# A change to a kernel

A Trainium2 kernel in Tile for eight cores. Each change is traced through the code before it is run; then its result is given, and at the end why.

## The inputs

From the reference program:

~~~python
kernel_name = 'mk_vit_tower_d1_tok_img1024_r4_73d1cf'
~~~

The reference program's inputs, by name, type and shape, before any split over the cores:

~~~text
x: bfloat16 [16, 3, 256, 256]
L0_tok_scharr: bfloat16 [2, 1, 3, 3]
L0_attn_w_qkv: bfloat16 [3072, 256]
L0_attn_w_out: bfloat16 [256, 1024]
L0_ffn_sim_matrix: bfloat16 [256, 16]
L0_ffn_gates: bfloat16 [16]
L0_ffn_q_proj: bfloat16 [16, 256, 128]
L0_ffn_k_proj: bfloat16 [16, 256, 128]
L0_ffn_v_proj: bfloat16 [16, 256, 128]
L0_ffn_o_proj: bfloat16 [16, 128, 256]
~~~

## The kernel

This version passes the check below. Parts that the changes do not touch are left out, as marked.

~~~python
import math
import ml_dtypes
import numpy as np
import concourse.bass as bass
import concourse.tile as tile
from concourse import mybir
BF = mybir.dt.bfloat16
F32 = mybir.dt.float32
I32 = mybir.dt.int32
F32R = mybir.dt.float32r
A = mybir.AluOpType
AF = mybir.ActivationFunctionType
AX = mybir.AxisListType.X
PSUM = bass.MemoryType.PSUM
NI = 2
BIAS = {"": -7.7, "a00": 43.4, "a01": 89.4, "a02": 28.8, "a03": 30.8, "a10": -19.6, "a11": -38.5, "a13": -18.7, "band1": 23.0, "c01": 1.0, "c1": -11.1, "c10": 24.1, "c11": 3.6, "conv0": 6.5, "gd0": 39.6, "gd1": -4.4, "if0": 10.4, "if1": -1.2, "k0": 2.3, "k1": 3.9, "ln0": -2.4, "ln1": -68.8, "o00": 1.8, "o01": -12.7, "o11": -18.2, "op0": 45.2, "op1": -0.5, "p00": -30.7, "p01": -2.4, "p02": -16.0, "p11": 16.6, "p12": -6.4, "p13": -12.9, "q0": 41.8, "q1": -12.7, "r0": 1.0, "r1": -11.2, "rc": -65.0, "s01": 3.1, "s10": 16.7, "s11": -38.1, "v0": -5.2, "v0_": 12.0, "v1": -15.2, "wo": -2.8, "wt0": -16.8, "wt1": -17.8, "z0": 0.1, "z1": 15.0}
SLACK = {("Pool", "DVE"): 0.36, ("DVE", "Pool"): 4.09, ("DVE", "ACT"): 7.67, ("ACT", "DVE"): 4.61}
GRAY = (0.2989, 0.587, 0.114)
def input_shard_spec():
    return {"x": (("core_a", "core_b", "hbm"), None, None, None)}
def _tables():
    p = np.arange(128)
# ... lines 23 to 36 left out
class Buf:
    def __init__(self, kind=None, tile=None, mk=None, avail=0.0):
        self.kind, self.tile, self.mk, self.avail = kind, tile, mk, avail
        self.hist, self.slot, self.users = [], None, []
    def __call__(self):
        return self.tile
class Op:
    __slots__ = ("alts", "eng", "dur", "fn", "deps", "new", "tag", "pri", "left", "fin", "start", "uses", "succ", "avail", "idx", "own")
    def hold(self, b):
        b.users.append(self)
        self.uses.append(b)
        return self
class Sched:
    LAT = {"same": 0.09, "cross": 0.22}
    def __init__(self):
        self.ops = []
        self.tag = ""
    def op(self, eng, dur, fn, r=(), w=()):
        o = Op()
        o.own = self
        o.alts = eng if isinstance(eng, list) else [(eng, dur)]
        o.fn, o.tag = fn, self.tag
        o.deps, o.new, o.uses, o.succ, o.avail, o.idx = set(), [], [], [], 0.0, len(self.ops)
        for wr, lst in ((False, r), (True, w)):
            for x in lst:
                b, key = x if isinstance(x, tuple) else (x, None)
                o.avail = max(o.avail, b.avail)
                for p, k2, w2 in b.hist:
                    if (wr or w2) and (key is None or k2 is None or key == k2) and p is not o and p.own is self:
                        o.deps.add(p)
                b.hist.append((o, key, wr))
                if o not in b.users:
                    b.users.append(o)
                if b not in o.uses:
                    o.uses.append(b)
        self.ops.append(o)
        return o
    def gap(self, a, eng):
        if a.eng == eng:
            return 0.0 if eng == "PE" else self.LAT["same"]
        return self.LAT["cross"]
    def run(self, slots, engines, bias, slack):
        for o in self.ops:
            o.succ, o.eng = [], None
        for o in self.ops:
            for d in o.deps:
                d.succ.append(o)
            for b in o.uses:
                b.slot = None
        for o in reversed(self.ops):
            e, t = o.alts[0]
            o.pri = t + max([x.pri + (self.LAT["cross"] if e != x.alts[0][0] else 0.0 if e == "PE" else self.LAT["same"]) for x in o.succ], default=0.0)
            o.left, o.fin = len(o.deps), None
        for o in self.ops:
            o.pri += bias.get(o.tag, 0.0)
# ... lines 92 to 94 left out
        def push(o):
            for e, d in o.alts:
                ready[e].append((max([o.avail] + [p.fin + self.gap(p, e) for p in o.deps]), d, o))
        for o in self.ops:
            if not o.left:
                push(o)
        free, order, pend = dict(engines), [], {}
        def slots_for(o):
            got, t = [], 0.0
            for b in o.uses:
                if b.kind is None or b.slot is not None:
                    continue
                best = None
                for s in slots[b.kind]:
                    if owner[s] is None and s not in got and (best is None or freed[s] < freed[best]):
                        best = s
                if best is None:
                    return None, 0.0
                got.append(best)
                t = max(t, freed[best])
            return got, t
        strict = True
        while len(order) < len(self.ops):
            best = None
            for e, cand in ready.items():
                lst = []
                for t, d, o in cand:
                    if best is not None and max(t, free[e]) >= best[0]:
                        continue
                    got, ts = slots_for(o)
                    if got is None:
                        continue
                    st = max(t, ts, free[e])
                    if strict and len(o.alts) > 1 and any(st + d > max(free[e2], t, ts) + d2 + slack.get((e, e2), 0.0) for e2, d2 in o.alts if e2 != e):
                        continue
                    lst.append((st, o, got, d))
                if not lst:
                    continue
                t0 = min(x[0] for x in lst)
                t, o, got, d = max((x for x in lst if x[0] <= t0 + 1e-9), key=lambda x: x[1].pri)
                if best is None or t < best[0]:
                    best = (t, o, got, d, e)
            if best is None and strict:
                strict = False
                continue
            assert best is not None, "no op can start"
            strict = True
            t, o, got, d, e = best
            for e2, _ in o.alts:
                ready[e2] = [x for x in ready[e2] if x[2] is not o]
            o.eng, o.dur, o.start, o.fin = e, d, t, t + d
            free[e] = o.fin
            order.append(o)
            o.new = [b for b in o.uses if b.kind is not None and b.slot is None]
            for b, s in zip(o.new, got):
                b.slot, owner[s] = s, b
                pend[b] = len(b.users)
            for b in o.uses:
                if b.kind is not None:
                    pend[b] -= 1
                    if not pend[b]:
                        owner[b.slot] = None
                        freed[b.slot] = max(u.fin for u in b.users) + self.LAT["cross"]
            for x in o.succ:
                x.left -= 1
                if not x.left:
                    push(x)
        self.order = order
        return max(o.fin for o in order)
def kernel(tc, ins, outs):
    nc = tc.nc
# ... lines 166 to 174 left out
    with (
        tc.tile_pool(name="const", bufs=1) as cp,
        tc.tile_pool(name="work", bufs=1) as wp,
        tc.tile_pool(name="small", bufs=2) as sp,
        tc.tile_pool(name="psum", bufs=1, space=PSUM) as pp,
    ):
        ectx = tc.tile_pool(name="early", bufs=1)
        ep = ectx.__enter__()
        late = {}
        D = Sched()
        op = D.op
        def K(tile, avail=0.0):
            return Buf(tile=tile, avail=avail)
        def bank(shape, dtype=F32, kind="G"):
            n = 1
            for s in shape[1:]:
                n *= s
            def mk(slot):
                t = pp.tile([128, 512 if dtype != BF else 1024], dtype, name=slot)
                v = t[0:shape[0], 0:n]
                if len(shape) == 3:
                    v = v.rearrange("p (a b) -> p a b", a=shape[1])
                elif len(shape) == 4:
                    v = v.rearrange("p (a b c) -> p a b c", a=shape[1], b=shape[2])
                return v
            return Buf(kind, mk=mk)
        def sb(kind, shape, dtype=BF, pool=None):
            def mk(slot):
                return (pool() if pool else wp).tile(shape, dtype, name=slot)
            return Buf(kind, mk=mk)
        def small(shape, dtype=F32):
            nsm[0] += 1
            name = f"sm{nsm[0]}"
            return Buf(tile=cp.tile(shape, dtype, name=name))
        nsm = [0]
        warm = ep.tile([128, 512], BF, name="warm")
        wj = cp.tile([128, 1], F32, name="wj")
        xin = [K(ep.tile([128, 2, 3, 256], BF, name=f"x{i}"), (4.0, 11.1)[i]) for i in range(NI)]
        def loadx(i, r):
            nc.sync.dma_start(out=xin[i]()[:, r, :, :], in_=x_d[i, :, r * 128:(r + 1) * 128, :].rearrange("c p w -> p c w"))
        sch = K(cp.tile([128, 18], BF, name="sch"), 2.5)
        diag = K(cp.tile([128, 518], BF, name="diag"), 2.5)
# ... lines 217 to 220 left out
        sim = K(cp.tile([128, 2, 16], BF, name="sim"), 4.2)
        nc.sync.dma_start(out=sim()[:], in_=sim_d[:, :].rearrange("(p a) e -> p a e", a=2))
        gts = K(cp.tile([128, 16], BF, name="gts"), 4.2)
        nc.sync.dma_start(out=gts()[:], in_=gates_d[:].partition_broadcast(128))
        idb = diag()[:, 390:518]
        wnat = [K(ep.tile([128, 8, 256], BF, name=f"wnat{q}"), 5.9 + 1.6 * q) for q in range(3)]
        for q in range(3):
            nc.sync.dma_start(out=wnat[q]()[:], in_=wqkv_d[q * 1024:(q + 1) * 1024, :].rearrange("(b p) c -> p b c", p=128))
        rope = K(cp.tile([128, 3, 256], BF, name="rope"), 9.7)
        nc.sync.dma_start(out=rope()[:].rearrange("p a b -> p (a b)"), in_=rope_t[:, :])
        mask = K(cp.tile([128, 320], BF, name="mask"), 10.0)
# ... lines 232 to 234 left out
        wonat = K(ep.tile([128, 2, 1024], BF, name="wonat"), 12.7)
        nc.sync.dma_start(out=wonat()[:], in_=wout_d[:, :].rearrange("(b p) c -> p b c", p=128))
        mw = []
        for k, nm in enumerate(("q", "k", "v")):
            t = K(cp.tile([128, 16, 2, 128], BF, name=f"mw{nm}"), 15.9 + 3.2 * k)
            nc.sync.dma_start(out=t()[:].rearrange("p e a h -> p e (a h)"), in_=ins[f"L0_ffn_{nm}_proj"][:, :, :].rearrange("e (p a) h -> p e (a h)", a=2))
            mw.append(t)
        ow = K(cp.tile([128, 16, 256], BF, name="ow"), 25.5)
        nc.sync.dma_start(out=ow()[:], in_=ins["L0_ffn_o_proj"][:, :, :].rearrange("e h c -> h e c"))
        every = [cp.tile([128, 8, 256], BF, name=f"ev{k}") for k in range(4)]
        ov = out[:, :, :].rearrange("(s i) (t p) c -> i t p s c", i=NI, p=128)
        cctx = tc.collective(replica_groups=[list(range(8))], shared_outs=[e[:] for e in every], sems=4)
        cc_ = cctx.__enter__()
        engines = {mybir.EngineType.PE, mybir.EngineType.Activation, mybir.EngineType.DVE, mybir.EngineType.Pool}
        region = tc.manual_schedule(engines=engines)
        region.__enter__()
        nc.gpsimd.memset(warm[:], 0.0)
        nc.scalar.activation(out=wj[:], in_=warm[:, 0:1], func=AF.Exp)
        wps = pp.tile([128, 512], F32, name="b7")
        for _ in range(14):
            nc.tensor.matmul(wps[:], lhsT=warm[:, 0:128], rhs=warm[:], start=True, stop=True)
        mh = K(cp.tile([128, 16], F32, name="mh"))
        nc.gpsimd.memset(mh()[:], -0.5)
        zbs = []
        for o in range(2):
            zb = K(ep.tile([128, 3, 384], F32R, name=f"zb{o}"))
            nc.gpsimd.memset(zb()[:, :, 0:127].bitcast(F32), 0.0)
            nc.gpsimd.memset(zb()[:, :, 257:384].bitcast(F32), 0.0)
            zbs.append(zb)
        grays = []
        for i in range(NI):
            g = K(ep.tile([128, 2, 258], F32R, name=f"gray{i}"))
            nc.gpsimd.memset(g()[:, :, 0:1].bitcast(F32), 0.0)
            nc.gpsimd.memset(g()[:, :, 257:258].bitcast(F32), 0.0)
            grays.append(g)
        idf = K(cp.tile([128, 128], F32, name="idf"))
        nc.gpsimd.tensor_copy(idf()[:], idb)
        onesf = K(cp.tile([128, 128], F32, name="onesf"))
        nc.gpsimd.memset(onesf()[:], 1.0)
        ptile = {}
        for b in range(4):
            t = cp.tile([128, 2, 384], BF, name=f"pt{b}")
            nc.gpsimd.memset(t[:, :, 320:384], 0.0)
            ptile[f"pt{b}"] = t
        vt = []
        for i in range(NI):
            t = K(cp.tile([128, 2, 16, 65], BF, name=f"vt{i}"))
            nc.gpsimd.memset(t()[:, :, :, 64:65], 1.0)
            vt.append(t)
        V, S_, G_ = nc.vector, nc.scalar, nc.gpsimd
        def CP(n, bf_src=False, dve=None):
            return [("ACT", 0.05 + 0.000836 * n), ("DVE", 0.065 + (0.00052 if bf_src else 0.00104) * n)]
        def TT(n):
            return [("DVE", 0.068 + 0.00052 * n), ("Pool", 0.03 + 0.002 * n)]
        ENG = {"ACT": nc.scalar, "DVE": nc.vector, "Pool": nc.gpsimd}
        def CPY(e, dst, src):
            return nc.scalar.copy(dst, src) if e == "ACT" else nc.vector.tensor_copy(dst, src)
        def act_t(n):
            return 0.05 + 0.000836 * n
        def mm_t(n):
            return 0.000513 * n
        s18 = small([128, 18])
        op("DVE", 0.08, lambda _e: V.tensor_scalar(out=s18()[:], in0=sch()[:], scalar1=0.5, scalar2=None, op0=A.mult), [sch], [s18])
        def bands(o):
            D.tag = f"band{o}"
            for dx in range(3):
                t1, t2 = sb("bt1", [128, 130], F32, lambda: ep), sb("bt2", [128, 130], F32, lambda: ep)
                sc = [s18()[:, o * 9 + dy * 3 + dx:o * 9 + dy * 3 + dx + 1] for dy in range(3)]
                op("ACT", 0.295, lambda _e, t1=t1, sc=sc: S_.activation(out=t1()[:], in_=diag()[:, 0:130], func=AF.Copy, scale=sc[0]), [diag, s18], [t1])
                op("DVE", 0.265, lambda _e, t1=t1, t2=t2, sc=sc: V.scalar_tensor_tensor(out=t2()[:], in0=diag()[:, 130:260], scalar=sc[1], in1=t1()[:], op0=A.mult, op1=A.add), [diag, s18, t1], [t2])
                op("DVE", 0.265, lambda _e, t2=t2, sc=sc, dx=dx: V.scalar_tensor_tensor(out=zbs[o]()[:, dx, 127:257], in0=diag()[:, 260:390], scalar=sc[2], in1=t2()[:], op0=A.mult, op1=A.add), [diag, s18, t2], [(zbs[o], dx)])
        snr = K(cp.tile([128, 2, 16], F32R, name="snr"))
        sig = K(cp.tile([128, 16], F32, name="sig"))
        def router_consts():
            D.tag = "rc"
            simq, csx, csr, cd, sg, sg1 = small([128, 2, 16]), small([16, 1]), small([16, 1]), small([16, 16]), small([128, 16]), small([128, 16])
            cs, cb = bank([16, 1]), bank([128, 16])
            op("DVE", 0.1, lambda _e: V.tensor_tensor(out=simq()[:], in0=sim()[:], in1=sim()[:], op=A.mult), [sim], [simq])
            def f(_e):
                for cc in range(2):
                    nc.tensor.matmul(cs()[:], lhsT=simq()[:, cc, :], rhs=onesf()[:, 0:1], start=cc == 0, stop=cc == 1)
            op("PE", 0.2, f, [simq, onesf], [cs])
            op("DVE", 0.08, lambda _e: V.tensor_scalar(out=csx()[:], in0=cs()[:], scalar1=1e-24, scalar2=None, op0=A.max), [cs], [csx])
            op("Pool", 0.5, lambda _e: G_.tensor_tensor(out=csr()[:], in0=csx()[:], in1=mh()[0:16, 0:1], op=A.pow), [csx], [csr])
            op("DVE", 0.08, lambda _e: V.tensor_scalar(out=cd()[:], in0=idf()[0:16, 0:16], scalar1=csr()[:], scalar2=None, op0=A.mult), [csr, idf], [cd])
            op("PE", 0.15, lambda _e: nc.tensor.matmul(cb()[:], lhsT=onesf()[0:16, :], rhs=cd()[:], start=True, stop=True), [cd], [cb])
            op("DVE", 0.12, lambda _e: V.tensor_tensor(out=snr()[:], in0=sim()[:], in1=cb()[:].unsqueeze(1).to_broadcast([128, 2, 16]), op=A.mult), [cb, sim], [snr])
            op("ACT", 0.11, lambda _e: S_.activation(out=sg()[:], in_=gts()[:], func=AF.Exp, scale=-1.0), [gts], [sg])
            op("DVE", 0.08, lambda _e: V.tensor_scalar(out=sg1()[:], in0=sg()[:], scalar1=1.0, scalar2=None, op0=A.add), [sg], [sg1])
            op("DVE", 0.17, lambda _e: V.reciprocal(out=sig()[:], in_=sg1()[:]), [sg1], [sig])
        early_ops = []
        def gray(i):
            D.tag = f"gray{i}"
            xi, g = xin[i], grays[i]
            g0, g1 = sb("gg", [128, 2, 256], F32, lambda: ep), sb("gg", [128, 2, 256], F32, lambda: ep)
            op("ACT", 0.52, lambda _e: S_.mul(g0()[:], xi()[:, :, 0, :], GRAY[0]), [xi], [g0])
            op("DVE", 0.6, lambda _e: V.scalar_tensor_tensor(out=g1()[:], in0=xi()[:, :, 1, :], scalar=GRAY[1], in1=g0()[:], op0=A.mult, op1=A.add), [xi, g0], [g1])
            early_ops.append(op("DVE", 0.6, lambda _e: V.scalar_tensor_tensor(out=g()[:, :, 1:257], in0=xi()[:, :, 2, :], scalar=GRAY[2], in1=g1()[:], op0=A.mult, op1=A.add), [xi, g1], [g]))
        hs = [K(cp.tile([128, 2, 256], F32, name=f"h{i}")) for i in range(NI)]
        def conv(i):
            D.tag = f"conv{i}"
            g = grays[i]
            abs_ = []
            for o in range(2):
                e = bank([128, 2, 256], kind="S" if i == 0 else "G")
                def f1(_e, o=o, e=e):
                    for dx in range(3):
                        nc.tensor.matmul(e()[:, :, :], lhsT=zbs[o]()[:, dx, 128:256], rhs=g()[:, :, dx:dx + 256], start=dx == 0, stop=False)
                def f2(_e, o=o, e=e):
                    for dx in range(3):
                        nc.tensor.matmul(e()[:, 0, :], lhsT=zbs[o]()[:, dx, 0:128], rhs=g()[:, 1, dx:dx + 256], start=False, stop=False)
                        nc.tensor.matmul(e()[:, 1, :], lhsT=zbs[o]()[:, dx, 256:384], rhs=g()[:, 0, dx:dx + 256], start=False, stop=dx == 2)
                op("PE", mm_t(1536), f1, [zbs[o], g], [e])
                op("PE", mm_t(1536), f2, [zbs[o], g], [e])
                ab = sb("ab", [128, 2, 256], F32, lambda: ep)
                op("ACT", 0.478, lambda _e, e=e, ab=ab: S_.activation(out=ab()[:], in_=e()[:, :, :], func=AF.Abs), [e], [ab])
                abs_.append(ab)
            early_ops.append(op("DVE", 0.602, lambda _e: V.tensor_tensor(out=hs[i]()[:], in0=abs_[0]()[:], in1=abs_[1]()[:], op=A.add), abs_, [hs[i]]))
        def stats(h, mv):
            for r in range(2):
                st = small([128, 6])
                op("DVE", 0.335, lambda _e, r=r, st=st: V.bn_stats(out=st()[:], in_=h()[:, r, :]), [(h, r)], [st])
                op("DVE", 0.075, lambda _e, r=r, st=st: V.bn_aggr(out=mv()[:, r, :], in_=st()[:]), [st], [(mv, r)])
        xTs = [K(cp.tile([128, 2, 256], BF, name=f"xT{i}")) for i in range(NI)]
        def ln1(i):
            D.tag = f"ln{i}"
            h = hs[i]
            mv, vv, rs = small([128, 2, 2]), small([128, 2]), small([128, 2])
            stats(h, mv)
            op("DVE", 0.07, lambda _e: V.tensor_scalar(out=vv()[:], in0=mv()[:, :, 1], scalar1=1.0 + 1e-6, scalar2=1e-11, op0=A.mult, op1=A.add), [mv], [vv])
            op("Pool", 0.664, lambda _e: G_.tensor_tensor(out=rs()[:], in0=vv()[:], in1=mh()[:, 0:2], op=A.pow), [vv], [rs])
            xn = sb("xn", [128, 2, 256])
            tp = bank([128, 2, 256], BF)
            for r in range(2):
                op("DVE", 0.323, lambda _e, r=r: V.tensor_scalar(out=xn()[:, r, :], in0=h()[:, r, :], scalar1=mv()[:, r, 0:1], scalar2=rs()[:, r:r + 1], op0=A.subtract, op1=A.mult), [(h, r), mv, rs], [(xn, r)])
                def f(_e, r=r):
                    for cc in range(2):
                        nc.tensor.transpose(tp()[:, cc, r * 128:(r + 1) * 128], xn()[:, r, cc * 128:(cc + 1) * 128], idb)
                op("PE", 0.132, f, [(xn, r)], [(tp, r)])
            op(CP(512, True), 0, lambda _e: CPY(_e, xTs[i]()[:], tp()[:]), [tp], [xTs[i]])
        wT = [K(cp.tile([128, 2, 1024], BF, name=f"wT{q}")) for q in range(3)]
        woT = K(cp.tile([128, 8, 256], BF, name="woT"))
        def cpy(eng, dst, src):
            return nc.vector.tensor_copy(dst, src) if eng == "DVE" else nc.scalar.copy(dst, src)
        def wtrans(q):
            D.tag = f"wt{q}"
            for cc in range(2):
                tp = bank([128, 8, 128], BF, kind="S" if cc == 0 else "G")
                eng = "DVE" if cc == 0 else "ACT"
                def f(_e, cc=cc, tp=tp):
                    for b in range(8):
                        nc.tensor.transpose(tp()[:, b, :], wnat[q]()[:, b, cc * 128:(cc + 1) * 128], idb)
                op("PE", 8 * 0.066, f, [wnat[q], diag], [tp])
                for hf in range(2):
                    if q == 2:
                        fn = lambda _e, cc=cc, tp=tp, hf=hf, eng=eng: cpy(eng, wT[q]()[:, cc, hf * 512:(hf + 1) * 512], tp()[:, hf * 4:(hf + 1) * 4, :].rearrange("p a b -> p (a b)"))
                    else:
                        fn = lambda _e, cc=cc, tp=tp, hf=hf, eng=eng: cpy(eng, wT[q]()[:, cc, :].rearrange("p (g h j d) -> p h g j d", h=2, j=4, g=4)[:, hf],
                                                                     tp()[:].rearrange("p (g b) (j h d) -> p h g (b j) d", j=2, h=2, g=4)[:, hf])
                    early_ops.append(op(eng, 0.331 if eng == "DVE" else 0.478, fn, [tp], [(wT[q], (cc, hf))]))
        def wotrans():
            D.tag = "wo"
            for u in range(2):
                tp = bank([128, 4, 256], BF)
                def f(_e, u=u, tp=tp):
                    for b in range(4):
                        for cc in range(2):
                            nc.tensor.transpose(tp()[:, b, cc * 128:(cc + 1) * 128], wonat()[:, cc, (u * 4 + b) * 128:(u * 4 + b + 1) * 128], idb)
                op("PE", 8 * 0.066, f, [wonat, diag], [tp])
                early_ops.append(op(CP(1024, True), 0, lambda _e, u=u, tp=tp: CPY(_e, woT()[:, u * 4:u * 4 + 4, :], tp()[:]), [tp], [(woT, u)]))
        def vproj(i):
            D.tag = f"v{i}"
            for kb in range(2):
                for u in range(2):
                    vp = bank([128, 512])
                    def f(_e, kb=kb, u=u, vp=vp):
                        for cc in range(2):
                            nc.tensor.matmul(vp()[:], lhsT=xTs[i]()[:, cc, kb * 128:(kb + 1) * 128], rhs=wT[2]()[:, cc, u * 512:(u + 1) * 512], start=cc == 0, stop=cc == 1)
                    op("PE", mm_t(1024), f, [xTs[i], wT[2]], [vp])
                    op(CP(512), 0, lambda _e, kb=kb, u=u, vp=vp: CPY(_e, vt[i]()[:, kb, u * 8:(u + 1) * 8, 0:64], vp()[:].rearrange("p (a b) -> p a b", a=8)), [vp], [(vt[i], (kb, u))])
        aTs = [K(cp.tile([128, 8, 256], BF, name=f"aT{i}")) for i in range(NI)]
        rdall = K(cp.tile([128, NI * 8, 2, 2], F32, name="rdall"))
        def qkproj(i, g):
# ... lines 418 to 420 left out
            for w in range(2):
                qp = bank([128, 2, 256])
                def f(_e, w=w, qp=qp):
                    for hf in range(2):
                        for cc in range(2):
                            lh = wT[w]()[:, cc, bass.ds(g * 256 + hf * 128, 128)]
                            nc.tensor.matmul(qp()[:, hf, :], lhsT=lh, rhs=xT()[:, cc, :], start=cc == 0, stop=cc == 1)
# ... lines 428 to 434 left out
        def group(i, g):
            qk = qkproj(i, g)
            S = [bank([128, 512], kind="S") for _ in range(4)]
            D.tag = f"a{i}{g}"
            def fs(_e):
                for blk in range(2):
                    for hf in range(2):
                        for j in range(4):
                            pr = slice(32 * j, 32 * j + 32)
                            if blk == 0:
                                nc.tensor.matmul(S[j]()[:, 128:320], lhsT=qk()[pr, 1, hf, 0:128], rhs=qk()[pr, 0, hf, 0:192], start=hf == 0, stop=hf == 1)
                            else:
                                nc.tensor.matmul(S[j]()[:, 0:128], lhsT=qk()[pr, 1, hf, 128:256], rhs=qk()[pr, 0, hf, 128:256], start=hf == 0, stop=hf == 1)
# ... lines 448 to 450 left out
            for u in range(2):
                P = Buf("pt", mk=lambda slot: ptile[slot])
# ... lines 453 to 456 left out
                def fp(_e, u=u, P=P, pv=pv):
                    for jj in range(2):
                        hd = g * 4 + u * 2 + jj
                        nc.tensor.matmul(pv()[:, 0, jj, :], lhsT=P()[:, jj, 128:256], rhs=vt[i]()[:, 0, hd, :], start=True, stop=True)
                        nc.tensor.matmul(pv()[:, 1, jj, :], lhsT=P()[:, jj, 256:384], rhs=vt[i]()[:, 0, hd, :], start=True, stop=False)
                        nc.tensor.matmul(pv()[:, 1, jj, :], lhsT=P()[:, jj, 0:128], rhs=vt[i]()[:, 1, hd, :], start=False, stop=True)
# ... lines 463 to 468 left out
            def ft(_e):
                for u in range(2):
                    for qb in range(2):
                        nc.tensor.transpose(tp()[:, u, qb * 128:(qb + 1) * 128], aos[u]()[:, qb].rearrange("p a b -> p (a b)"), idb)
            op("PE", 4 * 0.066, ft, aos, [tp])
            op(CP(512, True), 0, lambda _e: CPY(_e, aTs[i]()[:, g * 2:g * 2 + 2, :], tp()[:]), [tp], [(aTs[i], g)])
        smt = [cp.tile([128, 2], F32, name=n) for n in ("smx", "snb", "srd")]
# ... lines 476 to 484 left out
                    def fs(_e, j=j, S=S):
                        pr = slice(32 * j, 32 * j + 32)
                        for qb in range(2):
                            for hf in range(2):
                                nc.tensor.matmul(S()[:, qb, :], lhsT=qk()[pr, 0, hf, qb * 128:(qb + 1) * 128], rhs=qk()[pr, 1, hf, :], start=hf == 0, stop=hf == 1)
# ... lines 490 to 500 left out
                        def ft(_e, P=P, t2=t2):
                            for kb in range(2):
                                nc.tensor.transpose(t2()[:, kb, :], P()[:, kb * 128:(kb + 1) * 128], idb)
# ... lines 504 to 507 left out
                    def fv(_e, PTs=PTs, pv=pv, j=j):
                        for qb in range(2):
                            for kb in range(2):
                                nc.tensor.matmul(pv()[:, qb, :], lhsT=PTs[qb]()[:, kb, :], rhs=vt[i]()[:, kb, bass.ds(g * 4 + j, 1), :].rearrange("p a b -> p (a b)"), start=kb == 0, stop=kb == 1)
# ... lines 512 to 516 left out
            def fo(_e):
                for u in range(2):
                    for qb in range(2):
                        nc.tensor.transpose(tp()[:, u, qb * 128:(qb + 1) * 128], aos[u]()[:, qb].rearrange("p a b -> p (a b)"), idb)
            op("PE", 4 * 0.066, fo, aos, [tp])
            op("DVE", 0.3, lambda _e: V.tensor_copy(aTs[i]()[:, bass.ds(g * 2, 2), :], tp()[:]), [tp], [aTs[i]])
        def guard(i):
            D.tag = f"gd{i}"
            flag = Buf(tile=cp.tile([1, 1], I32, name=f"flag{i}"))
# ... lines 526 to 531 left out
            cb = bank([1, 1], kind="T")
            op("PE", 0.1, lambda _e: nc.tensor.matmul(cb()[:], lhsT=ct()[:], rhs=onesf()[:, 0:1], start=True, stop=True), [ct, onesf], [cb])
            op("DVE", 0.25, lambda _e: V.tensor_scalar(out=flag()[:], in0=cb()[:], scalar1=128.0 * 32.0 - 0.5, scalar2=None, op0=A.is_lt), [cb], [flag])
            held = [bank([128, 512], kind="T")] + [sb(k, [128, 2, 2, 256]) for k in ("raw", "rt", "rt", "qk")]
            held += [sb("ao", [128, 2, 2, 64]) for _ in range((2, 4)[i])]
            held += [sb("xl", [128, 2, 256], F32), sb("P", [128, 256]), sb("P", [128, 256]), sb("PT", [128, 256]), sb("PT", [128, 256])] if i == 0 else [sb("raw", [128, 2, 256], F32)]
            for b in held:
                b.mk = lambda slot: None
# ... lines 540 to 543 left out
        def recover(i, flag, held):
            nonlocal D, op
            unsafe = nc.values_load(flag()[0:1, 0:1], min_val=0, max_val=1)
            with tc.If(unsafe > 0, preferred_fallthrough_block=True):
                main = D, op
                D = Sched()
                op = D.op
                with tc.For_i(0, 4, 1, hint_engines=()) as g:
                    safe_group(i, g)
                    for a, b in zip(D.ops, D.ops[1:]):
                        b.deps.add(a)
                    mine = {k: [] for k in slots}
                    for b in held:
                        mine["G" if b.kind == "T" else b.kind].append(b.slot)
                    D.run(mine, {"PE": 0.0, "ACT": 0.0, "DVE": 0.0, "Pool": 0.0}, {}, SLACK)
                    emit(D.order)
                D, op = main
        h1s = [K(cp.tile([128, 2, 256], F32, name=f"h1{i}")) for i in range(NI)]
        def oproj(i):
            D.tag = f"op{i}"
            for qb in range(2):
                o_ = bank([128, 256], kind=("T", "X")[i])
                for half in range(4):
                    def f(_e, qb=qb, half=half, o_=o_):
                        for b in range(half * 2, half * 2 + 2):
                            nc.tensor.matmul(o_()[:], lhsT=aTs[i]()[:, b, qb * 128:(qb + 1) * 128], rhs=woT()[:, b, :], start=b == 0, stop=b == 7)
                    op("PE", mm_t(512), f, [(aTs[i], half), (woT, half // 2)], [o_])
                op("DVE", 0.335, lambda _e, qb=qb, o_=o_: V.tensor_tensor(out=h1s[i]()[:, qb, :], in0=o_()[:], in1=hs[i]()[:, qb, :], op=A.add), [o_, hs[i]], [(h1s[i], qb)])
        fin = K(cp.tile([128, NI * 2, 256], BF, name="fin"))
        def tiny(dur, f, r, w):
            op("DVE", dur, f, r, w)
        def router(i, kind):
# ... lines 576 to 578 left out
            stats(h1, mv)
            tiny(0.07, lambda _e: V.tensor_scalar(out=ve()[:], in0=mv()[:, :, 1], scalar1=1e-5, scalar2=None, op0=A.add), [mv], [ve])
            op("Pool", 0.664, lambda _e: G_.tensor_tensor(out=r2()[:], in0=ve()[:], in1=mh()[:, 0:2], op=A.pow), [ve], [r2])
            tiny(0.07, lambda _e: V.scalar_tensor_tensor(out=nmr()[:], in0=mv()[:, :, 0], scalar=-1.0, in1=r2()[:], op0=A.mult, op1=A.mult), [mv, r2], [nmr])
            xl = sb("xl", [128, 2, 256], F32)
            tp = bank([128, 2, 256], kind=kind)
            for r in range(2):
                op("ACT", 0.493, lambda _e, r=r: S_.activation(out=xl()[:, r, :], in_=h1()[:, r, :], func=AF.Identity, scale=r2()[:, r:r + 1], bias=nmr()[:, r:r + 1]), [(h1, r), r2, nmr], [(xl, r)])
                def f(_e, r=r):
                    for cc in range(2):
                        nc.tensor.transpose(tp()[:, cc, r * 128:(r + 1) * 128], xl()[:, r, :].rearrange("p (c a) -> p c a", a=2)[:, :, cc], idf()[:])
                op("PE", 0.28, f, [(xl, r), idf], [(tp, r)])
            tiny(0.07, lambda _e: V.tensor_tensor(out=n2()[:], in0=r2()[:], in1=r2()[:], op=A.mult), [r2], [n2])
            tiny(0.07, lambda _e: V.scalar_tensor_tensor(out=n3()[:], in0=mv()[:, :, 1], scalar=256.0, in1=n2()[:], op0=A.mult, op1=A.mult), [mv, n2], [n3])
            tiny(0.07, lambda _e: V.tensor_scalar(out=n4()[:], in0=n3()[:], scalar1=1e-24, scalar2=None, op0=A.max), [n3], [n4])
            op("Pool", 0.664, lambda _e: G_.tensor_tensor(out=iv()[:], in0=n4()[:], in1=mh()[:, 0:2], op=A.pow), [n4], [iv])
            xr, xb = sb("xr", [128, 2, 256], F32R), sb("xb", [128, 2, 256])
            op(CP(512), 0, lambda _e: CPY(_e, xr()[:], tp()[:]), [tp], [xr])
            op(CP(512), 0, lambda _e: CPY(_e, xb()[:], tp()[:]), [tp], [xb])
            lp = bank([128, 2, 16], kind=kind)
            def f(_e):
                for r in range(2):
                    for cc in range(2):
                        nc.tensor.matmul(lp()[:, r, :], lhsT=xr()[:, cc, r * 128:(r + 1) * 128], rhs=snr()[:, cc, :], start=cc == 0, stop=cc == 1)
            op("PE", 0.12, f, [xr, snr], [lp])
            lg, t8, gm, ina, df, ex, fb, mk, em, se, ri = (small([128, 2, 16]), small([128, 2, 8]), small([128, 2]), small([128, 2]), small([128, 2, 16]), small([128, 2, 16]),
                                                           small([128, 2, 16]), small([128, 2, 16]), small([128, 2, 16]), small([128, 2]), small([128, 2]))
            wb = Buf(tile=cp.tile([128, 2, 16], BF, name=f"wb{i}"))
            for r in range(2):
                tiny(0.146, lambda _e, r=r: V.scalar_tensor_tensor(out=lg()[:, r, :], in0=lp()[:, r, :], scalar=iv()[:, r:r + 1], in1=sig()[:], op0=A.mult, op1=A.subtract), [lp, iv, sig], [(lg, r)])
                tiny(0.085, lambda _e, r=r: V.max(out=t8()[:, r, :], in_=lg()[:, r, :]), [(lg, r)], [(t8, r)])
            tiny(0.07, lambda _e: V.tensor_scalar(out=gm()[:], in0=t8()[:, :, 0], scalar1=0.0, scalar2=None, op0=A.max), [t8], [gm])
            tiny(0.07, lambda _e: V.tensor_scalar(out=ina()[:], in0=t8()[:, :, 0], scalar1=0.0, scalar2=None, op0=A.is_le), [t8], [ina])
            for r in range(2):
                tiny(0.138, lambda _e, r=r: V.tensor_scalar(out=df()[:, r, :], in0=lg()[:, r, :], scalar1=0.0, scalar2=gm()[:, r:r + 1], op0=A.max, op1=A.subtract), [lg, gm], [(df, r)])
            op("ACT", 0.12, lambda _e: S_.activation(out=ex()[:], in_=df()[:], func=AF.Exp), [df], [ex])
            for r in range(2):
                tiny(0.198, lambda _e, r=r: V.tensor_scalar(out=fb()[:, r, :], in0=lg()[:, r, :], scalar1=t8()[:, r, 1:2], scalar2=ina()[:, r:r + 1], op0=A.is_ge, op1=A.mult), [lg, t8, ina], [(fb, r)])
            tiny(0.102, lambda _e: V.scalar_tensor_tensor(out=mk()[:], in0=lg()[:], scalar=0.0, in1=fb()[:], op0=A.is_gt, op1=A.max), [lg, fb], [mk])
            tiny(0.102, lambda _e: V.tensor_tensor(out=em()[:], in0=ex()[:], in1=mk()[:], op=A.mult), [ex, mk], [em])
            tiny(0.102, lambda _e: V.tensor_reduce(out=se()[:], in_=em()[:], axis=AX, op=A.add), [em], [se])
            tiny(0.08, lambda _e: V.reciprocal(out=ri()[:], in_=se()[:]), [se], [ri])
            tiny(0.102, lambda _e: V.tensor_tensor(out=wb()[:], in0=em()[:], in1=ri()[:].unsqueeze(2).to_broadcast([128, 2, 16]), op=A.mult), [em, ri], [wb])
            return xb, wb
        def lpool():
            return late["p"]
        def moe(i, xb, wb, kind, first):
            h1 = h1s[i]
            D.tag = f"z{i}"
            WB = sb("WB", [128, 16, 256], BF, lpool)
            zs = [sb("zz", [128, 8, 2, 256], BF, lpool) for _ in range(2)]
            acc = [bank([128, 256], kind=kind) for _ in range(3)]
            for e2 in range(8):
                bp = bank([128, 2, 256], kind=kind)
                def f(_e, e2=e2, bp=bp):
                    for ee in range(2):
                        for r in range(2):
                            e = e2 * 2 + ee
                            nc.tensor.matmul(bp()[:, ee, r * 128:(r + 1) * 128], lhsT=wb()[:, r, e:e + 1].to_broadcast([128, 128]), rhs=idb, start=True, stop=True)
                op("PE", 4 * 0.066, f, [wb], [bp])
                o = op(CP(512), 0, lambda _e, e2=e2, bp=bp: CPY(_e, WB()[:, e2 * 2:e2 * 2 + 2, :], bp()[:]), [bp], [(WB, e2)])
                if first:
                    o.deps.update(early_ops)
                for ee in range(2):
                    e = e2 * 2 + ee
                    op(TT(512), 0, lambda _e, e=e: ENG[_e].tensor_tensor(out=zs[e // 8]()[:, e % 8], in0=xb()[:], in1=WB()[:, e:e + 1, :].to_broadcast([128, 2, 256]), op=A.mult), [xb, (WB, e2)], [(zs[e // 8], e)])
            qkT, q_done = [], []
            order = [(w, e) for e in range(16) for w in (0, 1)] + [(2, e) for e in range(16)]
            for w, e in order:
                D.tag = f"{'qkv'[w]}{i}"
                def f(_e, w=w, e=e):
                    for cc in range(2):
                        nc.tensor.matmul(acc[w]()[:], lhsT=mw[w]()[:, e, cc, :], rhs=zs[e // 8]()[:, e % 8, cc, :], start=e == 0 and cc == 0, stop=e == 15 and cc == 1)
                o = op("PE", mm_t(512), f, [mw[w], (zs[e // 8], e)], [acc[w]])
                if w == 2 and e == 0 and i == 0:
                    o.deps.add(q_done[0])
                if e == 15:
                    t = sb(f"qk{w}", [128, 256], F32R if w < 2 else BF)
                    q_done.append(op(CP(256), 0, lambda _e, t=t, w=w: CPY(_e, t()[:], acc[w]()[:]), [acc[w]], [t]))
                    qkT.append(t)
            sc = 1.0 / math.sqrt(128.0)
            D.tag = f"c{i}"
            tv = bank([128, 2, 128], BF, kind=kind)
            vv = sb("vv2", [128, 2, 128])
            def f(_e):
                for kb in range(2):
                    nc.tensor.transpose(tv()[:, kb, :], qkT[2]()[:, kb * 128:(kb + 1) * 128], idb)
            op("PE", 0.132, f, [qkT[2]], [tv])
            op(CP(256, True), 0, lambda _e: CPY(_e, vv()[:], tv()[:]), [tv], [vv])
            oe = sb("zz", [128, 16, 256], BF, lpool)
            for r in range(2):
                rc = slice(r * 128, (r + 1) * 128)
                D.tag = f"c{i}{r}"
                S = bank([128, 256], kind=kind)
                op("PE", 0.131, lambda _e, S=S, rc=rc: nc.tensor.matmul(S()[:], lhsT=qkT[0]()[:, rc], rhs=qkT[1]()[:], start=True, stop=True), [qkT[0], qkT[1]], [S])
                mx, nb, su, rs = [small([128, 1]) for _ in range(4)]
                op("DVE", 0.331, lambda _e, S=S, mx=mx: V.tensor_reduce(out=mx()[:], in_=S()[:], axis=AX, op=A.max), [S], [mx])
                op("DVE", 0.069, lambda _e, mx=mx, nb=nb: V.tensor_scalar(out=nb()[:], in0=mx()[:], scalar1=-sc, scalar2=None, op0=A.mult), [mx], [nb])
                P = sb("P", [128, 256])
                op("ACT", 0.45, lambda _e, S=S, P=P, nb=nb, su=su: S_.activation(out=P()[:], in_=S()[:], func=AF.Exp, scale=sc, bias=nb()[:], accum_out=su()[:]), [S, nb], [P, su])
                op("DVE", 0.075, lambda _e, rs=rs, su=su: V.reciprocal(out=rs()[:], in_=su()[:]), [su], [rs])
                tp2 = bank([128, 2, 128], BF, kind=kind)
                def f(_e, P=P, tp2=tp2):
                    for kb in range(2):
                        nc.tensor.transpose(tp2()[:, kb, :], P()[:, kb * 128:(kb + 1) * 128], idb)
                op("PE", 0.132, f, [P], [tp2])
                PT = sb("PT", [128, 2, 128])
                op(CP(256, True), 0, lambda _e, PT=PT, tp2=tp2: CPY(_e, PT()[:], tp2()[:]), [tp2], [PT])
                op2 = bank([128, 128], kind=kind)
                def f(_e, PT=PT, op2=op2):
                    for kb in range(2):
                        nc.tensor.matmul(op2()[:], lhsT=vv()[:, kb, :], rhs=PT()[:, kb, :], start=kb == 0, stop=kb == 1)
                op("PE", 0.132, f, [vv, PT], [op2])
                oT = sb("oT", [128, 128])
                op(CP(128), 0, lambda _e, oT=oT, op2=op2: CPY(_e, oT()[:], op2()[:]), [op2], [oT])
                D.tag = f"o{i}{r}"
                fb_ = bank([128, 256], kind=kind)
                for u in range(4):
                    op(TT(512), 0, lambda _e, u=u, rc=rc, oT=oT: ENG[_e].tensor_tensor(out=oe()[:, u * 4:u * 4 + 4, rc], in0=WB()[:, u * 4:u * 4 + 4, rc], in1=oT()[:].unsqueeze(1).to_broadcast([128, 4, 128]), op=A.mult), [WB, oT], [(oe, (r, u))])
                    def f(_e, u=u, rc=rc, fb_=fb_):
                        for e in range(u * 4, u * 4 + 4):
                            nc.tensor.matmul(fb_()[:], lhsT=oe()[:, e, rc], rhs=ow()[:, e, :], start=e == 0, stop=e == 15)
                    op("PE", mm_t(1024), f, [(oe, (r, u)), ow], [fb_])
                op("DVE", 0.396, lambda _e, r=r, fb_=fb_, rs=rs: V.scalar_tensor_tensor(out=fin()[:, i * 2 + r, :], in0=fb_()[:], scalar=rs()[:], in1=h1()[:, r, :], op0=A.mult, op1=A.add), [fb_, rs, (h1, r)], [(fin, i * 2 + r)])
                D.tag = f"s{i}{r}"
                op("Pool", 0.15, lambda _e, k=i * 2 + r: send(k), [(fin, i * 2 + r)], [])
        def send(k):
            n = cc_.remote_dma_broadcast_einops(every[k][:], fin()[:, k, :], remote_sem=cc_.sems[k], repeat="R p f -> S p R f")
            cc_.wait_inc(cc_.sems[k], n, acquire=[every[k][:]])
            nc.sync.dma_start(out=ov[k // 2, k % 2], in_=every[k][:])
# ... lines 709 to 729 left out
        slots = {"S": ["b0", "b1", "b2", "b3"], "G": ["b4", "b5", "b6"], "T": ["b7", "b4", "b5", "b6"], "M": ["b4", "b5", "b6"], "X": [f"b{k}" for k in range(8)], "pt": list(ptile),
                 "bt1": ["bt10", "bt11"], "bt2": ["bt20", "bt21"], "gg": [f"gg{k}" for k in range(4)], "ab": [f"ab{k}" for k in range(4)], "xn": ["xn"],
                 "raw": [f"raw{k}" for k in range(3)], "rt": [f"rt{k}" for k in range(4)], "qk": [f"qkr{k}" for k in range(3)], "ao": [f"ao{k}" for k in range(4)],
                 "xl": ["xl"], "xr": ["xr"], "xb": ["xb0", "xb1"], "WB": ["WB0", "WB1"], "zz": [f"zz{k}" for k in range(4)],
                 "qk0": ["qk00", "qk01"], "qk1": ["qk10", "qk11"], "qk2": ["qk20", "qk21"], "vv2": ["vv0", "vv1"], "P": ["P0", "P1"], "PT": ["PT0", "PT1"], "oT": ["oT0", "oT1"]}
        D.run(slots, {"PE": 6.8, "ACT": 1.8, "DVE": 0.0, "Pool": 4.4}, BIAS, SLACK)
        def emit(order):
            for o in order:
                for b in o.new:
                    if b.kind in ("WB", "zz") and "p" not in late:
                        ectx.__exit__(None, None, None)
                        late["ctx"] = tc.tile_pool(name="late", bufs=1, reuse_waits="tile")
                        late["p"] = late["ctx"].__enter__()
                    b.tile = b.mk(b.slot)
                o.fn(o.eng)
# ... lines 745 to 749 left out
~~~

## The check

Each version is built for the chip and then run in the instruction-level simulator with its race detector on. The run must end, and the outputs must be finite and agree with the reference within bounds. A version can fail by a data race, a semaphore race, a deadlock, NaN or inf, wrong values, a read of memory that it has not written, or a refusal by the build. The simulator fills memory that was never written with NaN and refuses most reads of bytes that still belong to an earlier tile. Tile gives a tile its slot at its first write; tiles of one tag take their slots in the order in which the code first writes them, while other ready work may be reordered; a deadlock over slots is found when the kernel is built. The race detector takes semaphore waits and drains, with what follows from them, as order. Queue order serves between TensorE's matmuls and transposes, except in the row-tile case below; on another engine it does not order a compute instruction's write after an earlier compute instruction's read, whatever the distance. It also counts as data races, when nothing orders them, two engines on one PSUM bank and 32-partition quadrant, reads included; two matmuls from different row tiles of one tiling mode into one bank and quadrant; and two Pool instructions in which different Q7 cores both read or both write the same 16 partitions, the cores being counted from each operand's start partition. A wait on an engine's compute instruction covers its earlier compute instructions. Most reads of SBUF or PSUM bytes last written under another tensor's name are refused, padding included.

## Change 1, to the kernel above

~~~diff
--- before.py
+++ after.py
@@ -144,6 +144,8 @@
                 ready[e2] = [x for x in ready[e2] if x[2] is not o]
             o.eng, o.dur, o.start, o.fin = e, d, t, t + d
             free[e] = o.fin
+            if o.tag[:2] == "if":
+                free = {k: max(v, t) + 0.45 for k, v in free.items()}
             order.append(o)
             o.new = [b for b in o.uses if b.kind is not None and b.slot is None]
             for b, s in zip(o.new, got):
@@ -281,6 +283,9 @@
             t = K(cp.tile([128, 2, 16, 65], BF, name=f"vt{i}"))
             nc.gpsimd.memset(t()[:, :, :, 64:65], 1.0)
             vt.append(t)
+        wb4 = [cp.tile([128, 2, 4, 32], BF, name=f"wb{i}") for i in range(NI)]
+        for t in wb4:
+            nc.gpsimd.memset(t[:], 0.0)
         V, S_, G_ = nc.vector, nc.scalar, nc.gpsimd
         def CP(n, bf_src=False, dve=None):
             return [("ACT", 0.05 + 0.000836 * n), ("DVE", 0.065 + (0.00052 if bf_src else 0.00104) * n)]
@@ -335,17 +340,21 @@
             D.tag = f"conv{i}"
             g = grays[i]
             abs_ = []
+            es = [bank([128, 2, 256], kind="S" if i == 0 else "G") for _ in range(2)]
             for o in range(2):
-                e = bank([128, 2, 256], kind="S" if i == 0 else "G")
-                def f1(_e, o=o, e=e):
+                def f1(_e, o=o):
                     for dx in range(3):
-                        nc.tensor.matmul(e()[:, :, :], lhsT=zbs[o]()[:, dx, 128:256], rhs=g()[:, :, dx:dx + 256], start=dx == 0, stop=False)
-                def f2(_e, o=o, e=e):
+                        nc.tensor.matmul(es[o]()[:, :, :], lhsT=zbs[o]()[:, dx, 128:256], rhs=g()[:, :, dx:dx + 256], start=dx == 0, stop=False)
+                op("PE", mm_t(1536), f1, [zbs[o], g], [es[o]])
+            def f2(_e):
+                for b in range(2):
                     for dx in range(3):
-                        nc.tensor.matmul(e()[:, 0, :], lhsT=zbs[o]()[:, dx, 0:128], rhs=g()[:, 1, dx:dx + 256], start=False, stop=False)
-                        nc.tensor.matmul(e()[:, 1, :], lhsT=zbs[o]()[:, dx, 256:384], rhs=g()[:, 0, dx:dx + 256], start=False, stop=dx == 2)
-                op("PE", mm_t(1536), f1, [zbs[o], g], [e])
-                op("PE", mm_t(1536), f2, [zbs[o], g], [e])
+                        for o in range(2):
+                            t = b ^ o
+                            rows, cols = ((slice(0, 32), slice(0, 128)), (slice(96, 128), slice(256, 384)))[t]
+                            nc.tensor.matmul(es[o]()[:, t, :], lhsT=zbs[o]()[rows, dx, cols], rhs=g()[rows, 1 - t, dx:dx + 256], start=False, stop=b == 1 and dx == 2)
+            op("PE", mm_t(1536), f2, zbs + [g], es)
+            for e in es:
                 ab = sb("ab", [128, 2, 256], F32, lambda: ep)
                 op("ACT", 0.478, lambda _e, e=e, ab=ab: S_.activation(out=ab()[:], in_=e()[:, :, :], func=AF.Abs), [e], [ab])
                 abs_.append(ab)
@@ -603,7 +612,7 @@
             op("PE", 0.12, f, [xr, snr], [lp])
             lg, t8, gm, ina, df, ex, fb, mk, em, se, ri = (small([128, 2, 16]), small([128, 2, 8]), small([128, 2]), small([128, 2]), small([128, 2, 16]), small([128, 2, 16]),
                                                            small([128, 2, 16]), small([128, 2, 16]), small([128, 2, 16]), small([128, 2]), small([128, 2]))
-            wb = Buf(tile=cp.tile([128, 2, 16], BF, name=f"wb{i}"))
+            wb, wq = Buf(tile=wb4[i]), Buf(tile=cp.tile([128, 256], BF, name=f"wq{i}"))
             for r in range(2):
                 tiny(0.146, lambda _e, r=r: V.scalar_tensor_tensor(out=lg()[:, r, :], in0=lp()[:, r, :], scalar=iv()[:, r:r + 1], in1=sig()[:], op0=A.mult, op1=A.subtract), [lp, iv, sig], [(lg, r)])
                 tiny(0.085, lambda _e, r=r: V.max(out=t8()[:, r, :], in_=lg()[:, r, :]), [(lg, r)], [(t8, r)])
@@ -618,8 +627,14 @@
             tiny(0.102, lambda _e: V.tensor_tensor(out=em()[:], in0=ex()[:], in1=mk()[:], op=A.mult), [ex, mk], [em])
             tiny(0.102, lambda _e: V.tensor_reduce(out=se()[:], in_=em()[:], axis=AX, op=A.add), [em], [se])
             tiny(0.08, lambda _e: V.reciprocal(out=ri()[:], in_=se()[:]), [se], [ri])
-            tiny(0.102, lambda _e: V.tensor_tensor(out=wb()[:], in0=em()[:], in1=ri()[:].unsqueeze(2).to_broadcast([128, 2, 16]), op=A.mult), [em, ri], [wb])
-            return xb, wb
+            tiny(0.2, lambda _e: V.tensor_tensor(out=wb()[:, :, :, 0:16], in0=em()[:].unsqueeze(2).to_broadcast([128, 2, 4, 16]), in1=ri()[:].unsqueeze(2).unsqueeze(3).to_broadcast([128, 2, 4, 16]), op=A.mult), [em, ri], [wb])
+            tw = bank([128, 256], BF, kind=kind)
+            def f(_e):
+                for r in range(2):
+                    nc.tensor.transpose(tw()[:, r * 128:(r + 1) * 128], wb()[:, r].rearrange("p j e -> p (j e)"), idb)
+            op("PE", 0.132, f, [wb], [tw])
+            op(CP(256, True), 0, lambda _e: CPY(_e, wq()[:], tw()[:]), [tw], [wq])
+            return xb, wq
         def lpool():
             return late["p"]
         def moe(i, xb, wb, kind, first):
@@ -628,20 +643,22 @@
             WB = sb("WB", [128, 16, 256], BF, lpool)
             zs = [sb("zz", [128, 8, 2, 256], BF, lpool) for _ in range(2)]
             acc = [bank([128, 256], kind=kind) for _ in range(3)]
-            for e2 in range(8):
-                bp = bank([128, 2, 256], kind=kind)
-                def f(_e, e2=e2, bp=bp):
+            for half in range(2):
+                bps = [bank([128, 2, 256], kind=("S", "X")[i]) for _ in range(4)]
+                def f(_e, half=half, bps=bps):
                     for ee in range(2):
-                        for r in range(2):
-                            e = e2 * 2 + ee
-                            nc.tensor.matmul(bp()[:, ee, r * 128:(r + 1) * 128], lhsT=wb()[:, r, e:e + 1].to_broadcast([128, 128]), rhs=idb, start=True, stop=True)
-                op("PE", 4 * 0.066, f, [wb], [bp])
-                o = op(CP(512), 0, lambda _e, e2=e2, bp=bp: CPY(_e, WB()[:, e2 * 2:e2 * 2 + 2, :], bp()[:]), [bp], [(WB, e2)])
-                if first:
-                    o.deps.update(early_ops)
-                for ee in range(2):
-                    e = e2 * 2 + ee
-                    op(TT(512), 0, lambda _e, e=e: ENG[_e].tensor_tensor(out=zs[e // 8]()[:, e % 8], in0=xb()[:], in1=WB()[:, e:e + 1, :].to_broadcast([128, 2, 256]), op=A.mult), [xb, (WB, e2)], [(zs[e // 8], e)])
+                        for q in range(4):
+                            rows, e = slice(32 * q, 32 * q + 32), half * 8 + q * 2 + ee
+                            nc.tensor.matmul(bps[q]()[:, ee, :], lhsT=idb[rows, 32 * q + e:32 * q + e + 1].to_broadcast([32, 128]), rhs=wb()[rows, :], start=True, stop=True)
+                op("PE", 0.33, f, [wb], bps)
+                for q in range(4):
+                    e2, bp = half * 4 + q, bps[q]
+                    o = op(CP(512), 0, lambda _e, e2=e2, bp=bp: CPY(_e, WB()[:, e2 * 2:e2 * 2 + 2, :], bp()[:]), [bp], [(WB, e2)])
+                    if first:
+                        o.deps.update(early_ops)
+                    for ee in range(2):
+                        e = e2 * 2 + ee
+                        op(TT(512), 0, lambda _e, e=e: ENG[_e].tensor_tensor(out=zs[e // 8]()[:, e % 8], in0=xb()[:], in1=WB()[:, e:e + 1, :].to_broadcast([128, 2, 256]), op=A.mult), [xb, (WB, e2)], [(zs[e // 8], e)])
             qkT, q_done = [], []
             order = [(w, e) for e in range(16) for w in (0, 1)] + [(2, e) for e in range(16)]
             for w, e in order:
~~~

### Trace

1. Hunks in order.
- `run`: after an op whose tag starts with "if", `free` is rebuilt with 0.45 added to every engine.
- Setup: `wb4`, two const tiles [128, 2, 4, 32] bf16, named wb0 and wb1, zeroed by Pool.
- `conv`: both banks `es` are made first; `f1` stays per `o`; one `f2` serves both banks, with 32-row operands at rows 0:32 and 96:128.
- `router`: `wb` becomes `wb4[i]`, `wq` [128, 256] is new, the last product writes four copies, and a transpose into bank `tw` plus a copy fill `wq`.
- `moe`: the broadcast matmuls become two halves of four banks `bps`, kind S for i=0 and X for i=1, each with its own 32-row slice.

2. `free = {k: max(v, t) + 0.45 ...}` rebinds a local dict with the same keys. `slots_for` reads `freed`, not `free`, and later lines read `free[e]` by name. The hunk alters estimated times, hence order and slots, but adds no instruction. Dependencies still come from `o.deps`. It affects timing estimates, and through them order and slots.

3. `wb4`: are all bytes written before the transpose reads them? `nc.gpsimd.memset(t[:], 0.0)` covers 2*4*32 elements, and DVE then writes `wb()[:, :, :, 0:16]`. The transpose reads `wb()[:, r]` flattened to 128 columns, so columns 16:32 of each copy are the memset zeros under the same name. The old tile of name wb{i} is removed by the same diff. The memset is not in `Sched`, but Tile tracks accesses and gives DVE its wait on Pool. Every byte has a writer.

4. The four-copy product: the output's free pattern is [2, 4, 16]; in0 is `em` with a step-0 dim of 4; in1 is `ri` with two step-0 dims. That is three free dims per operand, all in SBUF starting at partition 0. The values are em*ri for every copy, as before. The bf16 output has the same dtype as the old one.

5. `tw`: a transpose of [128, 128] bf16 for r=0 and r=1 fills 256 bf16 columns, 512 bytes of one bank. Counts are even and aligned, so the paired-slot writing of narrow transposes that the Trainium skill describes under PSUM does not displace data. After it, partition 32j+e of `wq` holds expert e's weights for 256 tokens.

6. `moe` values: first trip half=0, ee=0, q=0 gives e=0, rows 0:32, and identity column 0 selects `wq` row 0. A middle trip, half=1, ee=0, q=1, gives e=10, rows 32:64, and column 42 selects row 42 = 32+10. The last, half=1, ee=1, q=3, gives e=15, rows 96:128, and column 111 selects row 111 = 96+15. Each output is the broadcast of expert e, and `WB[e2*2:e2*2+2]` with e2 = half*4+q gets e = half*8+2q and the next. The numbers agree.

7. Do different row tiles meet in a `bps` bank? Within one half, bank q gets only row tile q, at ee=0 and ee=1. Both use start=True, but neither accumulates, so clearing the written-bits of the whole bank does no harm. In half 1 the slots may be dealt differently, so a bank that held row tile 1 could hold row tile 2. Between them stands the copy `CPY(_e, WB()..., bp()[:])`: it waits on PE, and the new PE write must wait for that read. That semaphore chain closes the question.

8. Slots for `bps`: the op asks for four at once. Kind S has exactly b0..b3; X has eight, of which `acc` takes three in all. The copies release each bank. The printed lines show no cycle, although the whole order cannot be formed since the call sequence is left out.

9. `conv` values. The band is written to columns 127:257. `zbs[o][:, dx, 0:128]` is therefore nonzero only in column 127, and `256:384` only in column 256. For a band of 130 columns made of shifted diagonals, column 127 needs only partition 0 and column 256 only partition 127. Slices 0:32 and 96:128 keep those. t=0 writes `es[o][:, 0]` from `g[0:32, 1]`; t=1 writes `es[o][:, 1]` from `g[96:128, 0]`, as in the removed lines. `_tables` is left out, so the diagonal content is taken from the way the removed code used it. Both operands of each matmul start at the same partition, 0 or 96, which are legal tile rows. The arithmetic is the same.

10. `conv` banks, by hand. Let es[0] be bank p and es[1] bank q.
- b=0, dx=0: o=0, t=0, row tile 0 into p; o=1, t=1, row tile 96 into q. The same for dx=1 and dx=2.
- b=1, dx=0: o=0, t=1, row tile 96 into p; o=1, t=0, row tile 0 into q. The same to dx=2.

So within a `b` the exclusive-or keeps neighbouring instructions of different row tiles in different banks. Does it also hold across the change of `b`?

11. At the change, b=0, dx=2, o=0 is row tile 0 into p, writing partitions 0..127 since M=128. Two matmuls later, b=1, dx=0, o=0 is row tile 96 into p, on the same four quadrants. The matmul between them goes from row tile 96 into q. Likewise q takes row tile 96 at b=0, dx=2, then row tile 0 at b=1, dx=0, two places later. The different free columns (`t` 0 or 1) do not help: both halves of the 512 fp32 columns lie in one 2 KiB bank, and the Trainium skill's PSUM page guards by bank and quadrant, not by address.

12. Is there an order between those writes? All of `f2` is a single `op` on PE, with no wait by another engine inside it; the only reader of `es`, the Abs activation, comes after it. The Trainium skill's TensorE page says matmuls start and complete in program order, but its PSUM page carries the vendor's warning that different row tiles may not access one bank at the same time and that software must synchronise them. The check likewise lets queue order serve between TensorE instructions except between matmuls from different row tiles of one tiling mode into one bank and quadrant. Tile gives two TensorE instructions queue order only, so it puts no semaphore between them. Both matmuls have 32 rows and 128 columns, hence one tiling mode. The pair is unordered.

13. Could `f1` be a shield? It uses all 128 rows, a different mode, and lies before all of `f2`, so it stands between none of the pairs. `conv` runs for each image on every schedule, whichever banks are dealt.

14. Weighing: the router and `moe` rewrites trace clean, and the scheduler edit only moves estimates, and with them order and slots. The fault is in `f2`: two row tiles write each `es` bank with nothing ordering them at b=0 to b=1, certain on every schedule and early in the kernel. The forecast is a data race reported on a PSUM bank of `es` in the first convolution; a refusal of the 32-row float32r operands is a lesser possibility, on which the Trainium skill does not say.

Verdict before the run: it fails with a data race (chance of passing: 14 in 100).

### Result

The version failed with a data race.

~~~text
concourse.bass_interp.WorkerRaceCondition: Worker process crashed during simulation: 1 (exit code 1), 2 (exit code 1), 3 (exit code 1), 4 (exit code 1), 5 (exit code 1), 6 (exit code 1), 7 (exit code 1), 8 (exit code 1)
Worker 1 raised bass_rust.PsumBankConflict: PSUM bank conflict (core 0): PE WRITE(b2_373) and the earlier PE WRITE(b2_373) both use PSUM bank 4, partitions 0-31, and nothing orders them: the earlier instruction is PE instruction #71 and engine PE is only synchronized with PE instructions through #0. PSUM collision: two Tensor Engine matmuls from different row tiles (stationary operands at SBUF partitions 0 and 96, tiling mode 32x128) write the same PSUM bank quadrant (partitions 0-127 and 0-127) without ordering. The PE array runs different row tiles of one tiling mode concurrently; on trn2 th [cut]
Prior Instruction I-383 :  PE Matmult out=[dt.float32@b2_373_set:[[512, 128], [1, 256]]] in=[dt.float32r@gray0_179_set+260:[[516, 32], [1, 256]], dt.float32r@zb0_173_set+768:[[1152, 32], [1, 128]]] start_tensor_calc=False stop_tensor_calc=False tile_size=(32, 128) tile_position=(0, 0)  layer=timed_kernel
Current Instruction I-385 :  PE Matmult out=[dt.float32@b2_373_set+256:[[512, 128], [1, 256]]] in=[dt.float32r@gray0_179_set+49536:[[516, 32], [1, 256]], dt.float32r@zb0_173_set+110848:[[1152, 32], [1, 128]]] start_tensor_calc=False stop_tensor_calc=False tile_size=(32, 128) tile_position=(96, 0)  layer=timed_kernel
Prior Instruction Traceback:
File "kernel.py", line 762, in kernel
emit(D.order)
File "kernel.py", line 761, in emit
o.fn(o.eng)
File "kernel.py", line 355, in f2
nc.tensor.matmul(es[o]()[:, t, :], lhsT=zbs[o]()[rows, dx, cols], rhs=g()[rows, 1 - t, dx:dx + 256], start=False, stop=b == 1 and dx == 2)
Current Instruction Traceb
~~~

## Trying a fix

Steps 10 to 12 found this fault. I-383 is `f2` at tile position (0, 0) into b2_373; I-385, two instructions later, is at (96, 0), offset 256, in the same tile and bank 4. A repair must give each bank one row tile. Indexing `es` by `t` supplies that and keeps the 32-row pairs.

~~~diff
--- before.py
+++ after.py
@@ -345,19 +345,19 @@
                 def f1(_e, o=o):
                     for dx in range(3):
-                        nc.tensor.matmul(es[o]()[:, :, :], lhsT=zbs[o]()[:, dx, 128:256], rhs=g()[:, :, dx:dx + 256], start=dx == 0, stop=False)
-                op("PE", mm_t(1536), f1, [zbs[o], g], [es[o]])
-            def f2(_e):
-                for b in range(2):
+                        for t in range(2):
+                            nc.tensor.matmul(es[t]()[:, o, :], lhsT=zbs[o]()[:, dx, 128:256], rhs=g()[:, t, dx:dx + 256], start=dx == 0, stop=False)
+                def f2(_e, o=o):
                     for dx in range(3):
-                        for o in range(2):
-                            t = b ^ o
+                        for t in range(2):
                             rows, cols = ((slice(0, 32), slice(0, 128)), (slice(96, 128), slice(256, 384)))[t]
-                            nc.tensor.matmul(es[o]()[:, t, :], lhsT=zbs[o]()[rows, dx, cols], rhs=g()[rows, 1 - t, dx:dx + 256], start=False, stop=b == 1 and dx == 2)
-            op("PE", mm_t(1536), f2, zbs + [g], es)
+                            nc.tensor.matmul(es[t]()[:, o, :], lhsT=zbs[o]()[rows, dx, cols], rhs=g()[rows, 1 - t, dx:dx + 256], start=False, stop=dx == 2)
+                op("PE", mm_t(1536), f1, [zbs[o], g], es)
+                op("PE", mm_t(768), f2, [zbs[o], g], es)
             for e in es:
                 ab = sb("ab", [128, 2, 256], F32, lambda: ep)
                 op("ACT", 0.478, lambda _e, e=e, ab=ab: S_.activation(out=ab()[:], in_=e()[:, :, :], func=AF.Abs), [e], [ab])
                 abs_.append(ab)
-            early_ops.append(op("DVE", 0.602, lambda _e: V.tensor_tensor(out=hs[i]()[:], in0=abs_[0]()[:], in1=abs_[1]()[:], op=A.add), abs_, [hs[i]]))
+            for t in range(2):
+                early_ops.append(op("DVE", 0.335, lambda _e, t=t: V.tensor_tensor(out=hs[i]()[:, t, :], in0=abs_[t]()[:, 0, :], in1=abs_[t]()[:, 1, :], op=A.add), [abs_[t]], [(hs[i], t)]))
         def stats(h, mv):
             for r in range(2):
~~~

Bank `es[0]` now receives only row tile 0 and `es[1]` only row tile 96, besides full-array matmuls. Each `o` finishes its sums before the next `start=True`, so cleared written-bits cost no partial sum. The two adds sum the same pairs into `hs`. New risks are a changed list schedule and both banks taken at once, yet three G banks suffice. The first fault stopped the run early, so the router, `moe` or slot order may still hide a second one. Chance of passing: 77 in 100.

The patched version passed the check.

The patched version passed, which confirms that one row tile per `es` bank closes the fault in the simulator; it was not run on a chip. The patch cures the fault, and the pairs of row tiles 0 and 96 in different banks stay. It gives up the single `f2` for both `o`, the 512-column matmuls of `f1` and the single add into `hs`. `bps` already gave each bank one row tile within a half. The sentence "A repair must give each bank one row tile" is too strict: a wait that holds the second row tile's write until the first's has completed would order the pair as well.

## Why change 1 failed

The deciding rule is in the check and the message, and the PSUM page carries the vendor's warning behind it: queue order does not serve between matmuls from different row tiles of one tiling mode into one bank and quadrant. The old `f2` used all 128 rows, so it had no row tiles. The hazard is real on a chip too, wherever two such writes overlap in time: the PSUM page measured error 1004 at four or more fp32 columns per matmul, and here there are 256.

The trace in hindsight. The forecast was right. Steps 10 and 11 decided it by listing the matmuls of `f2` and following bank p across the change of `b`; step 12 showed that nothing orders the two writes.

The failing run settles step 14's doubt about "a refusal of the 32-row float32r operands": they were built and simulated. Step 9 rested on the left-out `_tables` for the diagonals, and step 8 could not form the whole order. The patched version keeps the same row slices and the four-bank `bps`; it was built and its outputs agreed with the reference, which bears out both steps for its own schedule.

To carry over. When full-array matmuls are cut into 32-row tiles, list for each PSUM bank and quadrant which row tiles of one tiling mode write it, and see that a semaphore wait or a drain, direct or through a reader on another engine, stands between the writes of different row tiles; disjoint columns of one bank and an intervening matmul into another bank order nothing.
